# A change to a kernel

A Trainium2 kernel in Tile for eight cores. Each change is traced through the code before it is run; then its result is given, and at the end why.

## The inputs

From the reference program:

~~~python
kernel_name = 'mk_xattn_ffn_d1_seqx_r8_694b48'
~~~

The reference program's inputs, by name, type and shape, before any split over the cores:

~~~text
x: bfloat16 [8, 256, 128]
ctx_2048: bfloat16 [8, 512, 256]
L0_xattn_w_qkv: bfloat16 [384, 128]
L0_xattn_w_proj: bfloat16 [128, 128]
L0_xattn_b_proj: bfloat16 [128]
L0_ffn_conf_w: bfloat16 [8, 128]
L0_ffn_conf_b: bfloat16 [8]
L0_ffn_gate_w: bfloat16 [8, 512, 128]
L0_ffn_up_w: bfloat16 [8, 512, 128]
L0_ffn_down_w: bfloat16 [8, 128, 512]
L0_ffn_wealth: bfloat16 [8]
~~~

## The kernel

This version passes the check below.

~~~python
from concourse import bass, mybir
from concourse.masks import make_identity
F32 = mybir.dt.float32
BF = mybir.dt.bfloat16
ACT = mybir.ActivationFunctionType
ALU = mybir.AluOpType
AX = mybir.AxisListType
ENG = mybir.EngineType
SAFE = 60.0
GROUPS = [list(range(8))]
def input_shard_spec():
    d = ("core_a", "core_b", "hbm")
    return {
        "x": (d, None, None),
        "ctx_2048": (d, None, None),
        "L0_ffn_gate_w": (d, None, None),
        "L0_ffn_up_w": (d, None, None),
        "L0_ffn_down_w": (d, None, None),
    }
def kernel(tc, ins, outs):
    nc = tc.nc
    out = outs[0]
    x, ctx = ins["x"], ins["ctx_2048"]
    NI = 2
    with (
        tc.sbuf_pool(name="const", bufs=1) as cp,
        tc.sbuf_pool(name="work", bufs=3) as wp,
        tc.sbuf_pool(name="pexp", bufs=9) as pp,
        tc.psum_pool(name="psS", bufs=3) as psS,
        tc.psum_pool(name="psA", bufs=2) as psA,
    ):
        x_sb = cp.tile([128, 2, 128], BF, name="x_sb")
        wq_sb = cp.tile([128, 3, 128], BF, name="wq_sb")
        ctx_sb = cp.tile([128, 4, 256], BF, name="ctx_sb")
        nc.sync.dma_start(out=x_sb[:, 0, :], in_=x[0, 0:128, :])
        nc.sync.dma_start(out=wq_sb[:], in_=ins["L0_xattn_w_qkv"][:, :].rearrange("(t p) c -> p t c", p=128))
        nc.sync.dma_start(out=ctx_sb[:], in_=ctx[0].rearrange("(t p) c -> p t c", p=128))
        nc.sync.dma_start(out=x_sb[:, 1, :], in_=x[0, 128:256, :])
        gw_sb = cp.tile([128, 4, 128], BF, name="gw_sb")
        uw_sb = cp.tile([128, 4, 128], BF, name="uw_sb")
        dw_sb = cp.tile([128, 512], BF, name="dw_sb")
        nc.sync.dma_start(out=gw_sb[:], in_=ins["L0_ffn_gate_w"][0].rearrange("(t p) c -> p t c", p=128))
        nc.sync.dma_start(out=uw_sb[:], in_=ins["L0_ffn_up_w"][0].rearrange("(t p) c -> p t c", p=128))
        nc.sync.dma_start(out=dw_sb[:], in_=ins["L0_ffn_down_w"][0])
        wp_sb = cp.tile([128, 128], BF, name="wp_sb")
        nc.sync.dma_start(out=wp_sb[:], in_=ins["L0_xattn_w_proj"][:, :])
        cw_sb = cp.tile([8, 128], BF, name="cw_sb")
        nc.sync.dma_start(out=cw_sb[:], in_=ins["L0_ffn_conf_w"][:, :])
        bp_sb = cp.tile([128, 128], BF, name="bp_sb")
        nc.sync.dma_start(out=bp_sb[:], in_=ins["L0_xattn_b_proj"][:].partition_broadcast(128))
        cb_sb = cp.tile([1, 8], BF, name="cb_sb")
        nc.sync.dma_start(out=cb_sb[:], in_=ins["L0_ffn_conf_b"][:].unsqueeze(0))
        we_sb = cp.tile([128, 8], BF, name="we_sb")
        nc.sync.dma_start(out=we_sb[:], in_=ins["L0_ffn_wealth"][:].partition_broadcast(128))
        with tc.manual_schedule(engines={ENG.PE, ENG.Activation, ENG.DVE, ENG.Pool}):
            ident = cp.tile([128, 128], BF, name="ident")
            maskf = cp.tile([128, 16, 128], BF, name="maskf")
            msk = cp.tile([128, 16], BF, name="msk")
            warm = cp.tile([128, 512], BF, name="warm")
            epst = cp.tile([128, 1], F32, name="epst")
            ones1 = cp.tile([1, 128], BF, name="ones1")
            hwe = cp.tile([128, 8], F32, name="hwe")
            neghalf = cp.tile([128, 1], F32, name="neghalf")
            vx = cp.tile([128, 6, 16, 9], BF, name="vx")
            iota8 = cp.tile([128, 8], F32, name="iota8")
            nc.vector.memset(warm[:], 0.0)
            nc.vector.memset(epst[:], 1e-5)
            nc.gpsimd.memset(msk[:], 1.0)
            nc.gpsimd.affine_select(out=msk[:], in_=msk[:], pattern=[[-8, 16]], base=0, channel_multiplier=1, compare_op=ALU.is_ge, fill=0.0)
            nc.gpsimd.affine_select(out=msk[:], in_=msk[:], pattern=[[8, 16]], base=7, channel_multiplier=-1, compare_op=ALU.is_ge, fill=0.0)
            def mask_piece(i):
                nc.vector.tensor_copy(out=maskf[:, i * 4:i * 4 + 4, :], in_=msk[:, i * 4:i * 4 + 4].unsqueeze(2).to_broadcast([128, 4, 128]))
            make_identity(nc, ident[:])
            nc.gpsimd.memset(neghalf[:], -0.5)
            nc.gpsimd.memset(ones1[:], 1.0)
            nc.gpsimd.memset(vx[:, :, :, 8:9], 1.0)
            nc.gpsimd.iota(iota8[:], pattern=[[1, 8]], base=0, channel_multiplier=0, allow_small_or_imprecise_dtypes=True)
            def ln_stats(src, tag, act=False, mid=()):
                mid = list(mid)
                st = wp.tile([128, 6], F32, name="st", tag="st" + tag)
                mv = wp.tile([128, 2], F32, name="mv", tag="mv" + tag)
                rs = wp.tile([128, 1], F32, name="rs", tag="rs" + tag)
                nc.vector.bn_stats(out=st[:], in_=src)
                if mid:
                    mid.pop(0)()
                nc.vector.bn_aggr(out=mv[:], in_=st[:])
                if act:
                    nc.scalar.activation(out=rs[:], in_=mv[:, 1:2], func=ACT.Sqrt, bias=epst[:])
                    if mid:
                        mid.pop(0)()
                    nc.vector.reciprocal(out=rs[:], in_=rs[:])
                else:
                    nc.vector.tensor_scalar(out=mv[:, 1:2], in0=mv[:, 1:2], scalar1=1e-5, scalar2=None, op0=ALU.add)
                    nc.gpsimd.tensor_tensor(out=rs[:], in0=mv[:, 1:2], in1=neghalf[:], op=ALU.pow)
                    if mid:
                        mid.pop(0)()
                return mv, rs
            def ln_apply(src, dst, mv, rs):
                nc.vector.tensor_scalar(out=dst, in0=src, scalar1=mv[:, 0:1], scalar2=rs[:], op0=ALU.subtract, op1=ALU.mult)
            xn = cp.tile([128, 2, 128], BF, name="xn")
            wqT = cp.tile([128, 3, 128], BF, name="wqT")
            kT = cp.tile([128, 768], BF, name="kT")
            xnT = cp.tile([128, 256], BF, name="xnT")
            qT = cp.tile([128, 256], BF, name="qT")
            qblk = cp.tile([128, 2, 16, 128], BF, name="qblk")
            def warm_up(n):
                ps = psS.tile([128, 2, 512], F32, name="wps", tag="s")
                for i in range(n):
                    nc.tensor.matmul(ps[:, 0, :], warm[:, 0:128], warm[:], start=True, stop=True)
            def xn_transpose(t):
                ps = psA.tile([128, 128], BF, name="pst", tag="a")
                nc.tensor.transpose(ps[:], xn[:, t, :], ident[:])
                nc.vector.tensor_copy(out=xnT[:, t * 128:(t + 1) * 128], in_=ps[:])
            def q_proj(t):
                qk = psA.tile([128, 128], F32, name="qk", tag="a")
                nc.tensor.matmul(qk[:], wqT[:, 0, :], xnT[:, t * 128:(t + 1) * 128], start=True, stop=True)
                nc.vector.tensor_copy(out=qT[:, t * 128:(t + 1) * 128], in_=qk[:])
            def q_block(t, hq, eng):
                eng.tensor_tensor(
                    out=qblk[:, t, hq * 4:hq * 4 + 4, :],
                    in0=qT[:, t * 128:(t + 1) * 128].unsqueeze(1).to_broadcast([128, 4, 128]),
                    in1=maskf[:, hq * 4:hq * 4 + 4, :], op=ALU.mult)
            NOP = lambda: None
            warm_up(6)
            mask_piece(0)
            mask_piece(1)
            mv0, rs0 = ln_stats(x_sb[:, 0, :], "a", True, mid=[NOP, lambda: mask_piece(2)])
            nc.scalar.preload_act_table_set("exp_and_others")
            ln_apply(x_sb[:, 0, :], xn[:, 0, :], mv0, rs0)
            ps = psS.tile([128, 3, 128], BF, name="pst", tag="s")
            for t in range(3):
                nc.tensor.transpose(ps[:, t, :], wq_sb[:, t, :], ident[:])
            nc.vector.tensor_copy(out=wqT[:, 0, :], in_=ps[:, 0, :])
            mask_piece(3)
            xn_transpose(0)
            mv1, rs1 = ln_stats(x_sb[:, 1, :], "a", False)
            psk = psS.tile([128, 4, 128], BF, name="pst", tag="s")
            for t in range(4):
                nc.tensor.transpose(psk[:, t, :], ctx_sb[:, t, 0:128], ident[:])
            nc.scalar.copy(out=kT[:, 0:512], in_=psk[:].rearrange("p a b -> p (a b)"))
            nc.scalar.copy(out=wqT[:, 1:3, :], in_=ps[:, 1:3, :])
            q_proj(0)
            nc.gpsimd.tensor_copy(out=vx[:, 0:4, :, 0:8], in_=ctx_sb[:, :, 128:256].rearrange("p t (h d) -> p t h d", d=8))
            SC = 8 ** -0.5
            x1 = cp.tile([128, 2, 128], F32, name="x1")
            x2 = cp.tile([128, 2, 128], BF, name="x2")
            x2T = cp.tile([128, 256], BF, name="x2T")
            comb = cp.tile([128, 2, 8], F32, name="comb")
            xb = cp.tile([128, 2, 128], F32, name="xb")
            ob = cp.tile([128, 2, 128], BF, name="ob")
            wT = [cp.tile([128, 4, 128], BF, name=f"wT{j}") for j in range(3)]
            wall = [cp.tile([128, 8, 4, 128], BF, name=f"wall{j}") for j in range(3)]
            wpT = cp.tile([128, 128], BF, name="wpT")
            cwT = cp.tile([128, 8], BF, name="cwT")
            sps, pes = {}, {}
            def s_mm(g, mid=None, split=False):
                t, j = divmod(g, 12)
                if split:
                    sp = [psA.tile([128, 512], F32, name="sp1", tag="a") for _ in range(2)]
                    pes[g] = pp.tile([128, 2, 4, 128], BF, name="pe", tag="pe")
                else:
                    sps[g] = sp3 = psS.tile([128, 2, 512], F32, name="sp", tag="s")
                    sp = [sp3[:, b, :] for b in range(2)]
                for b in range(2):
                    kt, hq = divmod(2 * j + b, 4)
                    if mid:
                        mid(hq)
                    r = slice(hq * 32, hq * 32 + 32)
                    nc.tensor.matmul(sp[b][:], kT[r, kt * 128:(kt + 1) * 128],
                                     qblk[r, t, hq * 4:hq * 4 + 4, :].rearrange("p a b -> p (a b)"), start=True, stop=True)
                    if split:
                        nc.scalar.activation(out=pes[g][:, b].rearrange("p b c -> p (b c)"), in_=sp[b][:], func=ACT.Exp, scale=SC)
            def s_exp(g):
                sp = sps.pop(g)
                pes[g] = pe = pp.tile([128, 2, 4, 128], BF, name="pe", tag="pe")
                nc.scalar.activation(out=pe[:].rearrange("p a b c -> p a (b c)"), in_=sp[:], func=ACT.Exp, scale=SC)
            def pv_unit(o, pe, j):
                for b in range(2):
                    u = 2 * j + b
                    kt, hq = u // 4, u % 4
                    for hh in range(4):
                        h = hq * 4 + hh
                        nc.tensor.matmul(o[:, h, :], pe[:, b, hh, :], vx[:, kt, h, :],
                                         start=(u == 0 and hh == 0), stop=(kt == 5), skip_group_check=True)
            def self_x():
                xn_transpose(1)
            def self_kq():
                qk = psA.tile([128, 2, 256], F32, name="qk", tag="a")
                nc.tensor.matmul(qk[:, 0, :], wqT[:, 1, :], xnT[:], start=True, stop=True)
                nc.tensor.matmul(qk[:, 1, 0:128], wqT[:, 0, :], xnT[:, 128:256], start=True, stop=True)
                nc.vector.tensor_copy(out=kT[:, 512:768], in_=qk[:, 0, :])
                nc.vector.tensor_copy(out=qT[:, 128:256], in_=qk[:, 1, 0:128])
            def self_v():
                vs = psA.tile([128, 2, 128], F32, name="vs", tag="a")
                for t in range(2):
                    nc.tensor.matmul(vs[:, t, :], xnT[:, t * 128:(t + 1) * 128], wqT[:, 2, :], start=True, stop=True)
                nc.vector.tensor_copy(out=vx[:, 4:6, :, 0:8], in_=vs[:].rearrange("p t (h d) -> p t h d", d=8))
            def wtrans(j):
                srcw = (gw_sb, uw_sb, dw_sb)[j]
                ps = psA.tile([128, 4, 128], BF, name="pst", tag="a")
                for t in range(4):
                    s = srcw[:, t, :] if j < 2 else srcw[:, t * 128:(t + 1) * 128]
                    nc.tensor.transpose(ps[:, t, :], s, ident[:])
                nc.vector.tensor_copy(out=wT[j][:], in_=ps[:])
            def wgather(j):
                with tc.collective(replica_groups=GROUPS, shared_outs=[wall[j][:]], sems=1) as cc:
                    cc.remote_dma_broadcast_einops(
                        wall[j][:].rearrange("p r a b -> p r (a b)"), wT[j][:].rearrange("p a b -> p (a b)"), remote_sem=cc.sems[0], repeat="R p f -> S p R f")
                    cc.wait_inc(cc.sems[0], 16, acquire=[wall[j][:]])
            def small_trans():
                ps = psA.tile([128, 2, 128], BF, name="pst", tag="a")
                nc.tensor.transpose(ps[:, 0, :], wp_sb[:], ident[:])
                nc.tensor.transpose(ps[:, 1, 0:8], cw_sb[:], ident[0:8, 0:8])
                nc.vector.tensor_copy(out=wpT[:], in_=ps[:, 0, :])
                nc.vector.tensor_copy(out=cwT[:], in_=ps[:, 1, 0:8])
                nc.gpsimd.tensor_scalar(out=hwe[:], in0=we_sb[:], scalar1=0.5, scalar2=None, op0=ALU.mult)
                for t in range(2):
                    nc.gpsimd.tensor_tensor(out=xb[:, t, :], in0=x_sb[:, t, :], in1=bp_sb[:], op=ALU.add)
            def chain(t, o):
                S = {}
                def d0():
                    rd = wp.tile([128, 16], F32, name="rd")
                    nc.vector.reciprocal(out=rd[:], in_=o[:, :, 8])
                    S["a"] = a = wp.tile([128, 16, 8], BF, name="a")
                    nc.vector.tensor_tensor(out=a[:], in0=o[:, :, 0:8], in1=rd[:].unsqueeze(2).to_broadcast([128, 16, 8]), op=ALU.mult)
                def p1():
                    ps = psA.tile([128, 128], BF, name="pst", tag="a")
                    nc.tensor.transpose(ps[:], S["a"][:].rearrange("p h d -> p (h d)"), ident[:])
                    S["aT"] = aT = wp.tile([128, 128], BF, name="aT")
                    nc.vector.tensor_copy(out=aT[:], in_=ps[:])
                def p2a():
                    pj = psA.tile([128, 128], F32, name="pj", tag="a")
                    nc.tensor.matmul(pj[:], aT_fb[:, t * 128:(t + 1) * 128], wpT[:], start=True, stop=False)
                    nc.tensor.matmul(pj[:], S["aT"][:], wpT[:], start=False, stop=True)
                    nc.vector.tensor_tensor(out=x1[:, t, :], in0=pj[:], in1=xb[:, t, :], op=ALU.add)
                    S["st"] = st = wp.tile([128, 6], F32, name="st", tag="stb")
                    nc.vector.bn_stats(out=st[:], in_=x1[:, t, :])
                def p2b():
                    S["mv"] = mv = wp.tile([128, 2], F32, name="mv", tag="mvb")
                    S["rs"] = rs = wp.tile([128, 1], F32, name="rs", tag="rsb")
                    nc.vector.bn_aggr(out=mv[:], in_=S["st"][:])
                    nc.vector.tensor_scalar(out=mv[:, 1:2], in0=mv[:, 1:2], scalar1=1e-5, scalar2=None, op0=ALU.add)
                    nc.gpsimd.tensor_tensor(out=rs[:], in0=mv[:, 1:2], in1=neghalf[:], op=ALU.pow)
                def p2c():
                    ln_apply(x1[:, t, :], x2[:, t, :], S["mv"], S["rs"])
                def p3():
                    ps = psA.tile([128, 128], BF, name="pst", tag="a")
                    nc.tensor.transpose(ps[:], x2[:, t, :], ident[:])
                    nc.vector.tensor_copy(out=x2T[:, t * 128:(t + 1) * 128], in_=ps[:])
                def p4():
                    S["lg"] = lg = psA.tile([128, 8], F32, name="lg", tag="a")
                    nc.tensor.matmul(lg[:], ones1[:], cb_sb[:], start=True, stop=False)
                    nc.tensor.matmul(lg[:], x2T[:, t * 128:(t + 1) * 128], cwT[:], start=False, stop=True)
                def p5():
                    S["z"] = z = wp.tile([128, 8], F32, name="z")
                    nc.scalar.activation(out=z[:], in_=S["lg"][:], func=ACT.Tanh, scale=0.5)
                def p6a():
                    z = S["z"]
                    nc.vector.scalar_tensor_tensor(out=z[:], in0=z[:], scalar=1.0, in1=hwe[:], op0=ALU.add, op1=ALU.mult)
                    S["m8"] = m8 = wp.tile([128, 8], F32, name="m8")
                    nc.vector.max(out=m8[:], in_=z[:])
                def p6b():
                    z, m8 = S["z"], S["m8"]
                    S["dl"] = dl = wp.tile([128, 1], F32, name="dl")
                    nc.vector.tensor_tensor(out=dl[:], in0=m8[:, 0:1], in1=m8[:, 1:2], op=ALU.subtract)
                    i8 = wp.tile([128, 8], mybir.dt.uint32, name="i8")
                    nc.vector.max_index(i8[:], m8[:], z[:])
                    idf = wp.tile([128, 2], F32, name="idf")
                    nc.gpsimd.tensor_copy(out=idf[:], in_=i8[:, 0:2])
                    hot = [wp.tile([128, 8], F32, name=f"hot{i}") for i in range(2)]
                    for i in range(2):
                        nc.gpsimd.tensor_scalar(out=hot[i][:], in0=iota8[:], scalar1=idf[:, i:i + 1], scalar2=0.5, op0=ALU.is_equal, op1=ALU.mult)
                    S["sum"] = sm = wp.tile([128, 8], F32, name="sm")
                    S["dif"] = df = wp.tile([128, 8], F32, name="df")
                    nc.gpsimd.tensor_tensor(out=df[:], in0=hot[0][:], in1=hot[1][:], op=ALU.subtract)
                    nc.gpsimd.tensor_tensor(out=sm[:], in0=hot[0][:], in1=hot[1][:], op=ALU.add)
                def p7a():
                    nc.scalar.activation(out=S["dl"][:], in_=S["dl"][:], func=ACT.Tanh, scale=0.5)
                def p7b():
                    nc.vector.scalar_tensor_tensor(out=comb[:, t, :], in0=S["dif"][:], scalar=S["dl"][:], in1=S["sum"][:], op0=ALU.mult, op1=ALU.add)
                return dict(d0=d0, p1=p1, p2a=p2a, p2b=p2b, p2c=p2c, p3=p3, p4=p4, p5=p5, p6a=p6a, p6b=p6b, p7a=p7a, p7b=p7b)
            def f_gu(t, e):
                gu = psS.tile([128, 2, 4, 128], F32, name="gu", tag="s")
                for half in range(2):
                    for c in range(4):
                        nc.tensor.matmul(gu[:, half, c, :], wall[half][:, e, c, :], x2T[:, t * 128:(t + 1) * 128], start=True, stop=True)
                return gu
            F = {}
            def f_gu_(u):
                F[u] = {"gu": f_gu(*u)}
            def f_silu(u, tanh=False):
                F[u]["sil"] = sil = wp.tile([128, 4, 128], BF, name="sil")
                if tanh:
                    nc.scalar.activation(out=sil[:], in_=F[u]["gu"][:, 0], func=ACT.Tanh, scale=0.5)
                else:
                    nc.scalar.activation(out=sil[:], in_=F[u]["gu"][:, 0], func=ACT.Silu)
            def f_mul(u, tanh=False):
                gu, sil = F[u]["gu"], F[u]["sil"]
                F[u]["hh"] = hh = wp.tile([128, 4, 128], BF, name="hh")
                if tanh:
                    th = wp.tile([128, 4, 128], BF, name="th")
                    nc.vector.scalar_tensor_tensor(out=th[:], in0=sil[:], scalar=1.0, in1=gu[:, 0], op0=ALU.add, op1=ALU.mult)
                    nc.vector.scalar_tensor_tensor(out=hh[:], in0=gu[:, 1], scalar=0.5, in1=th[:], op0=ALU.mult, op1=ALU.mult)
                else:
                    nc.vector.tensor_tensor(out=hh[:], in0=gu[:, 1], in1=sil[:], op=ALU.mult)
            def f_down(u):
                t, e = u
                F[u]["dn"] = dn = psA.tile([128, 128], F32, name="dn", tag="a")
                for c in range(4):
                    nc.tensor.matmul(dn[:], F[u]["hh"][:, c, :], wall[2][:, e, c, :], start=(c == 0), stop=(c == 3))
            def f_acc(u):
                t, e = u
                dn = F.pop(u)["dn"]
                if e < 6:
                    sc = wp.tile([128, 128], F32, name="sc")
                    if t == 1 or e >= NI:
                        nc.scalar.activation(out=sc[:], in_=dn[:], func=ACT.Copy, scale=comb[:, t, e:e + 1])
                    else:
                        nc.vector.tensor_scalar(out=sc[:], in0=dn[:], scalar1=comb[:, t, e:e + 1], scalar2=None, op0=ALU.mult)
                    nc.gpsimd.tensor_tensor(out=x1[:, t, :], in0=sc[:], in1=x1[:, t, :], op=ALU.add)
                else:
                    nc.vector.scalar_tensor_tensor(
                        out=(x1 if e < 7 else ob)[:, t, :], in0=dn[:], scalar=comb[:, t, e:e + 1], in1=x1[:, t, :], op0=ALU.mult, op1=ALU.add)
            every = cp.tile([128, 2, 8, 128], BF, name="every")
            def send(t):
                with tc.collective(replica_groups=GROUPS, shared_outs=[every[:, t]], sems=1) as cc:
                    cc.remote_dma_broadcast_einops(every[:, t], ob[:, t, :], remote_sem=cc.sems[0], repeat="R p f -> S p R f")
                    cc.wait_inc(cc.sems[0], 16, acquire=[every[:, t]])
                nc.sync.dma_start(out=out[:, t * 128:(t + 1) * 128, :].rearrange("b p c -> p b c"), in_=every[:, t])
            sq = cp.tile([128, 1024], BF, name="sq")
            nmax = cp.tile([16, 4], F32, name="nmax")
            okt = cp.tile([16, 2], BF, name="okt")
            flag = cp.tile([1, 1], mybir.dt.int32, name="flag")
            af = cp.tile([128, 2, 16, 8], BF, name="af")
            aT_fb = cp.tile([128, 256], BF, name="aT_fb")
            def sq_ctx():
                nc.vector.tensor_tensor(out=sq[:, 0:512], in0=kT[:, 0:512], in1=kT[:, 0:512], op=ALU.mult)
            def sq_self():
                nc.gpsimd.memset(okt[:, 1:2], 1.0)
                nc.gpsimd.memset(aT_fb[:], 0.0)
                nc.vector.tensor_tensor(out=sq[:, 512:768], in0=kT[:, 512:768], in1=kT[:, 512:768], op=ALU.mult)
                nc.vector.tensor_tensor(out=sq[:, 768:1024], in0=qT[:], in1=qT[:], op=ALU.mult)
            def norm_ctx():
                pn = psA.tile([16, 512], F32, name="pn", tag="a")
                nc.tensor.matmul(pn[:], msk[:], sq[:, 0:512], start=True, stop=True)
                nc.vector.tensor_reduce(out=nmax[:, 0:1], in_=pn[:], axis=AX.X, op=ALU.max)
            def norm_self():
                pn = psA.tile([16, 2, 256], F32, name="pn", tag="a")
                nc.tensor.matmul(pn[:].rearrange("p a b -> p (a b)"), msk[:], sq[:, 512:1024], start=True, stop=True)
                nc.vector.tensor_reduce(out=nmax[:, 1:3], in_=pn[:], axis=AX.X, op=ALU.max)
                nc.vector.tensor_tensor(out=nmax[:, 3:4], in0=nmax[:, 0:1], in1=nmax[:, 1:2], op=ALU.max)
                nc.vector.tensor_tensor(out=nmax[:, 3:4], in0=nmax[:, 3:4], in1=nmax[:, 2:3], op=ALU.mult)
                nc.vector.tensor_scalar(out=okt[:, 0:1], in0=nmax[:, 3:4], scalar1=8.0 * SAFE * SAFE, scalar2=None, op0=ALU.is_le)
            pfs = {}
            def norm_count():
                pfs[0] = pf = psA.tile([1, 1], F32, name="pf", tag="a")
                nc.tensor.matmul(pf[:], okt[:, 0:1], okt[:, 1:2], start=True, stop=True)
            def norm_flag():
                nc.vector.tensor_scalar(out=flag[:], in0=pfs[0][:], scalar1=15.5, scalar2=None, op0=ALU.is_lt)
            def true_max_attention():
                for hq in range(4):
                    q_block(1, hq, nc.vector)
                for t in range(2):
                    with tc.For_i(0, 16) as h:
                        ql = qblk[:, t, bass.ds(h, 1), :].rearrange("p a b -> p (a b)")
                        sp = psS.tile([128, 2, 512], F32, name="sp", tag="s")
                        sf = sp[:].rearrange("p a b -> p (a b)")
                        nc.tensor.matmul(sf[:, 0:512], ql, kT[:, 0:512], start=True, stop=True)
                        nc.tensor.matmul(sf[:, 512:768], ql, kT[:, 512:768], start=True, stop=True)
                        nm = wp.tile([128, 1], F32, name="nm")
                        nc.vector.tensor_reduce(out=nm[:], in_=sf[:, 0:768], axis=AX.X, op=ALU.max)
                        nc.vector.tensor_scalar(out=nm[:], in0=nm[:], scalar1=-SC, scalar2=None, op0=ALU.mult)
                        pq = wp.tile([128, 768], BF, name="pq")
                        nc.scalar.activation(out=pq[:], in_=sf[:, 0:768], func=ACT.Exp, scale=SC, bias=nm[:])
                        pt = psA.tile([128, 6, 128], BF, name="pt", tag="a")
                        for kt in range(6):
                            nc.tensor.transpose(pt[:, kt, :], pq[:, kt * 128:(kt + 1) * 128], ident[:])
                        pT = wp.tile([128, 6, 128], BF, name="pT")
                        nc.vector.tensor_copy(out=pT[:], in_=pt[:])
                        of = sf[:, 768:777]
                        for kt in range(6):
                            nc.tensor.matmul(of, pT[:, kt, :], vx[:, kt, bass.ds(h, 1), :].rearrange("p a b -> p (a b)"), start=(kt == 0), stop=(kt == 5))
                        rf = wp.tile([128, 1], F32, name="rf")
                        nc.vector.reciprocal(out=rf[:], in_=of[:, 8:9])
                        nc.vector.tensor_scalar(out=af[:, t, bass.ds(h, 1), :].rearrange("p a b -> p (a b)"), in0=of[:, 0:8], scalar1=rf[:], scalar2=None, op0=ALU.mult)
                    pt = psA.tile([128, 128], BF, name="pt", tag="a")
                    nc.tensor.transpose(pt[:], af[:, t].rearrange("p h d -> p (h d)"), ident[:])
                    nc.vector.tensor_copy(out=aT_fb[:, t * 128:(t + 1) * 128], in_=pt[:])
                nc.vector.memset(kT[:], 0.0)
                nc.vector.memset(qblk[:], 0.0)
                nc.vector.memset(vx[:, :, :, 0:8], 0.0)
                for pe in pes.values():
                    nc.vector.memset(pe[:], 1.0)
                for o in O.values():
                    nc.vector.memset(o[:], 0.0)
                for sp in sps.values():
                    nc.vector.memset(sp[:], 0.0)
            qb = lambda hq: q_block(0, hq, nc.vector)
            def qb_first(hq):
                qb(hq)
                if hq == 1:
                    ln_apply(x_sb[:, 1, :], xn[:, 1, :], mv1, rs1)
            def qb_one(hq):
                q_block(1, hq, nc.vector)
            def do_if():
                fv = nc.values_load(flag[0:1, 0:1], min_val=0, max_val=1, skip_runtime_bounds_check_because="only whether it is zero is used")
                with tc.If(fv, preferred_fallthrough_block=False):
                    true_max_attention()
            O = {}
            def pv(g):
                t, j = divmod(g, 12)
                if j == 0:
                    O[t] = psA.tile([128, 16, 9], F32, name="o", tag="a")
                pv_unit(O[t], pes.pop(g), j)
            C = {}
            def ch(t, n):
                def f():
                    if t not in C:
                        C[t] = chain(t, O[t])
                    C[t][n]()
                return f
            def fn(f, *a):
                return lambda: f(*a)
            u0, u1, u2, u3 = (0, 0), (0, 1), (0, 2), (0, 3)
            items = {
                0: [self_kq, sq_self],
                1: [norm_ctx],
                2: [norm_self, self_v, fn(wtrans, 0), fn(wgather, 0)],
                3: [fn(pv, 0), fn(pv, 1), norm_count, norm_flag],
                4: [fn(pv, 2), fn(pv, 3)],
                5: [do_if, fn(wtrans, 1), fn(wgather, 1), fn(qb_one, 0), fn(qb_one, 1)],
                6: [fn(pv, 4), fn(pv, 5), fn(wtrans, 2), fn(wgather, 2), fn(qb_one, 2), fn(qb_one, 3)],
                7: [fn(pv, 6)],
                8: [fn(pv, 7), small_trans],
                9: [fn(pv, 8)],
                10: [fn(pv, 9)],
                11: [fn(pv, 10)],
                12: [fn(pv, 11), ch(0, "d0")],
                13: [ch(0, "p1"), fn(pv, 12)],
                14: [ch(0, "p2a"), ch(0, "p2b"), fn(pv, 13)],
                15: [ch(0, "p2c"), fn(pv, 14)],
                16: [fn(pv, 15)],
                17: [ch(0, "p3"), fn(pv, 16)],
                18: [ch(0, "p4"), fn(f_gu_, u0), fn(pv, 17)],
                19: [ch(0, "p5"), fn(f_silu, u0, True), fn(f_mul, u0, True), fn(pv, 18)],
                20: [ch(0, "p6a"), ch(0, "p6b"), fn(pv, 19), fn(f_gu_, u1)],
                21: [ch(0, "p7a"), fn(pv, 20), fn(f_down, u0), ch(0, "p7b"), fn(f_acc, u0)],
                22: [fn(f_silu, u1, True), fn(f_mul, u1, True), fn(pv, 21)],
                23: [fn(pv, 22), fn(f_gu_, u2), fn(f_down, u1), fn(pv, 23), ch(1, "d0"), fn(f_acc, u1)],
            }
            s_mm(0, qb_first, split=True)
            s_mm(1, qb)
            sq_ctx()
            xn_transpose(1)
            s_mm(2)
            for g in range(24):
                if g > 0:
                    s_exp(g)
                if 3 <= g + 2 < 24 and g >= 1:
                    s_mm(g + 2)
                for f in items[g]:
                    f()
            units = [(0, e) for e in range(NI, 8)] + [(1, e) for e in range(8)]
            n = len(units)
            f_silu(units[0])
            f_gu_(units[1])
            ch(1, "p1")()
            f_gu_(units[2])
            pre = {1: ["p2a"]}
            post = {1: ["p2b"], 2: ["p2c"], 3: ["p3"], 4: ["p6a"], 5: ["p6b"], 6: [], 7: ["p7b"]}
            late = {3: "p4"}
            act = {4: "p5", 6: "p7a"}
            for k in range(n + 1):
                if k + 1 < n:
                    f_silu(units[k + 1])
                if k in act:
                    ch(1, act[k])()
                if k < n:
                    for c in pre.get(k, ()):
                        ch(1, c)()
                    f_mul(units[k])
                if k >= 1:
                    f_down(units[k - 1])
                for c in post.get(k, ()):
                    ch(1, c)()
                if k >= 1:
                    f_acc(units[k - 1])
                    if units[k - 1][1] == 7:
                        send(units[k - 1][0])
                    if k + 2 < n:
                        f_gu_(units[k + 2])
                if k in late:
                    ch(1, late[k])()
~~~

## The check

Each version is built for the chip and then run in the instruction-level simulator with its race detector on. The run must end, and the outputs must be finite and agree with the reference within bounds. A version can fail by a data race, a semaphore race, a deadlock, NaN or inf, wrong values, a read of memory that it has not written, or a refusal by the build. The simulator fills memory that was never written with NaN and refuses most reads of bytes that still belong to an earlier tile. Tile gives a tile its slot at its first write; tiles of one tag take their slots in the order in which the code first writes them, while other ready work may be reordered; a deadlock over slots is found when the kernel is built.

## Change 1, to the kernel above

~~~diff
--- before.py
+++ after.py
@@ -21,7 +21,8 @@
     nc = tc.nc
     out = outs[0]
     x, ctx = ins["x"], ins["ctx_2048"]
-    NI = 2
+    NI = 4
+    WARM = range(14, 20)
     with (
         tc.sbuf_pool(name="const", bufs=1) as cp,
         tc.sbuf_pool(name="work", bufs=3) as wp,
@@ -54,7 +55,6 @@
         nc.sync.dma_start(out=we_sb[:], in_=ins["L0_ffn_wealth"][:].partition_broadcast(128))
         with tc.manual_schedule(engines={ENG.PE, ENG.Activation, ENG.DVE, ENG.Pool}):
             ident = cp.tile([128, 128], BF, name="ident")
-            maskf = cp.tile([128, 16, 128], BF, name="maskf")
             msk = cp.tile([128, 16], BF, name="msk")
             warm = cp.tile([128, 512], BF, name="warm")
             epst = cp.tile([128, 1], F32, name="epst")
@@ -65,12 +65,12 @@
             iota8 = cp.tile([128, 8], F32, name="iota8")
             nc.vector.memset(warm[:], 0.0)
             nc.vector.memset(epst[:], 1e-5)
+            wqm = cp.tile([128, 544], BF, name="wqm")
+            nc.vector.memset(wqm[:], 0.0)
+            make_identity(nc, ident[:])
             nc.gpsimd.memset(msk[:], 1.0)
             nc.gpsimd.affine_select(out=msk[:], in_=msk[:], pattern=[[-8, 16]], base=0, channel_multiplier=1, compare_op=ALU.is_ge, fill=0.0)
             nc.gpsimd.affine_select(out=msk[:], in_=msk[:], pattern=[[8, 16]], base=7, channel_multiplier=-1, compare_op=ALU.is_ge, fill=0.0)
-            def mask_piece(i):
-                nc.vector.tensor_copy(out=maskf[:, i * 4:i * 4 + 4, :], in_=msk[:, i * 4:i * 4 + 4].unsqueeze(2).to_broadcast([128, 4, 128]))
-            make_identity(nc, ident[:])
             nc.gpsimd.memset(neghalf[:], -0.5)
             nc.gpsimd.memset(ones1[:], 1.0)
             nc.gpsimd.memset(vx[:, :, :, 8:9], 1.0)
@@ -102,7 +102,7 @@
             kT = cp.tile([128, 768], BF, name="kT")
             xnT = cp.tile([128, 256], BF, name="xnT")
             qT = cp.tile([128, 256], BF, name="qT")
-            qblk = cp.tile([128, 2, 16, 128], BF, name="qblk")
+            qblk = cp.tile([128, 2, 4, 128], BF, name="qblk")
             def warm_up(n):
                 ps = psS.tile([128, 2, 512], F32, name="wps", tag="s")
                 for i in range(n):
@@ -111,35 +111,33 @@
                 ps = psA.tile([128, 128], BF, name="pst", tag="a")
                 nc.tensor.transpose(ps[:], xn[:, t, :], ident[:])
                 nc.vector.tensor_copy(out=xnT[:, t * 128:(t + 1) * 128], in_=ps[:])
-            def q_proj(t):
-                qk = psA.tile([128, 128], F32, name="qk", tag="a")
-                nc.tensor.matmul(qk[:], wqT[:, 0, :], xnT[:, t * 128:(t + 1) * 128], start=True, stop=True)
-                nc.vector.tensor_copy(out=qT[:, t * 128:(t + 1) * 128], in_=qk[:])
-            def q_block(t, hq, eng):
-                eng.tensor_tensor(
-                    out=qblk[:, t, hq * 4:hq * 4 + 4, :],
-                    in0=qT[:, t * 128:(t + 1) * 128].unsqueeze(1).to_broadcast([128, 4, 128]),
-                    in1=maskf[:, hq * 4:hq * 4 + 4, :], op=ALU.mult)
+            def q_block(t, ps, fills):
+                for j in range(4):
+                    nc.tensor.matmul(ps(j), wqm[:, j * 128:(j + 1) * 128], xnT[:, t * 128:(t + 1) * 128], start=True, stop=True)
+                fills()
             NOP = lambda: None
             warm_up(6)
-            mask_piece(0)
-            mask_piece(1)
-            mv0, rs0 = ln_stats(x_sb[:, 0, :], "a", True, mid=[NOP, lambda: mask_piece(2)])
+            mv0, rs0 = ln_stats(x_sb[:, 0, :], "a", True)
             nc.scalar.preload_act_table_set("exp_and_others")
-            ln_apply(x_sb[:, 0, :], xn[:, 0, :], mv0, rs0)
             ps = psS.tile([128, 3, 128], BF, name="pst", tag="s")
             for t in range(3):
                 nc.tensor.transpose(ps[:, t, :], wq_sb[:, t, :], ident[:])
-            nc.vector.tensor_copy(out=wqT[:, 0, :], in_=ps[:, 0, :])
-            mask_piece(3)
-            xn_transpose(0)
-            mv1, rs1 = ln_stats(x_sb[:, 1, :], "a", False)
+            ln_apply(x_sb[:, 0, :], xn[:, 0, :], mv0, rs0)
+            nc.vector.tensor_copy(
+                out=wqm[:].rearrange("p (j x) -> p j x", x=136)[:, :, 0:128].rearrange("p j (a b) -> p j a b", b=32)[:, :, :, 0:8],
+                in_=ps[:, 0, :].rearrange("p (a j d) -> p j a d", j=4, d=8))
             psk = psS.tile([128, 4, 128], BF, name="pst", tag="s")
             for t in range(4):
                 nc.tensor.transpose(psk[:, t, :], ctx_sb[:, t, 0:128], ident[:])
             nc.scalar.copy(out=kT[:, 0:512], in_=psk[:].rearrange("p a b -> p (a b)"))
-            nc.scalar.copy(out=wqT[:, 1:3, :], in_=ps[:, 1:3, :])
-            q_proj(0)
+            xn_transpose(0)
+            psq = psS.tile([128, 2, 512], F32, name="psq", tag="s")
+            def q_fill0():
+                for b, e in ((0, nc.vector.tensor_copy), (1, nc.scalar.copy)):
+                    e(out=qblk[:, 0, 2 * b:2 * b + 2, :], in_=psq[:, b, 0:256].rearrange("p (j c) -> p j c", c=128))
+            q_block(0, lambda j: psq[:, j // 2, (j % 2) * 128:(j % 2) * 128 + 128], q_fill0)
+            nc.vector.tensor_copy(out=wqT[:], in_=ps[:])
+            mv1, rs1 = ln_stats(x_sb[:, 1, :], "a", False)
             nc.gpsimd.tensor_copy(out=vx[:, 0:4, :, 0:8], in_=ctx_sb[:, :, 128:256].rearrange("p t (h d) -> p t h d", d=8))
             SC = 8 ** -0.5
             x1 = cp.tile([128, 2, 128], F32, name="x1")
@@ -153,23 +151,16 @@
             wpT = cp.tile([128, 128], BF, name="wpT")
             cwT = cp.tile([128, 8], BF, name="cwT")
             sps, pes = {}, {}
-            def s_mm(g, mid=None, split=False):
+            def s_mm(g):
                 t, j = divmod(g, 12)
-                if split:
-                    sp = [psA.tile([128, 512], F32, name="sp1", tag="a") for _ in range(2)]
-                    pes[g] = pp.tile([128, 2, 4, 128], BF, name="pe", tag="pe")
-                else:
-                    sps[g] = sp3 = psS.tile([128, 2, 512], F32, name="sp", tag="s")
-                    sp = [sp3[:, b, :] for b in range(2)]
+                sps[g] = sp = psS.tile([128, 2, 512], F32, name="sp", tag="s")
+                if g in WARM:
+                    nc.tensor.matmul(sp[:, 0, :], warm[:, 0:128], warm[:], start=True, stop=True)
                 for b in range(2):
                     kt, hq = divmod(2 * j + b, 4)
-                    if mid:
-                        mid(hq)
                     r = slice(hq * 32, hq * 32 + 32)
-                    nc.tensor.matmul(sp[b][:], kT[r, kt * 128:(kt + 1) * 128],
-                                     qblk[r, t, hq * 4:hq * 4 + 4, :].rearrange("p a b -> p (a b)"), start=True, stop=True)
-                    if split:
-                        nc.scalar.activation(out=pes[g][:, b].rearrange("p b c -> p (b c)"), in_=sp[b][:], func=ACT.Exp, scale=SC)
+                    nc.tensor.matmul(sp[:, b, :], kT[r, kt * 128:(kt + 1) * 128],
+                                     qblk[r, t, :, :].rearrange("p a b -> p (a b)"), start=True, stop=True)
             def s_exp(g):
                 sp = sps.pop(g)
                 pes[g] = pe = pp.tile([128, 2, 4, 128], BF, name="pe", tag="pe")
@@ -187,9 +178,12 @@
             def self_kq():
                 qk = psA.tile([128, 2, 256], F32, name="qk", tag="a")
                 nc.tensor.matmul(qk[:, 0, :], wqT[:, 1, :], xnT[:], start=True, stop=True)
-                nc.tensor.matmul(qk[:, 1, 0:128], wqT[:, 0, :], xnT[:, 128:256], start=True, stop=True)
+                nc.tensor.matmul(qk[:, 1, :], wqT[:, 0, :], xnT[:], start=True, stop=True)
                 nc.vector.tensor_copy(out=kT[:, 512:768], in_=qk[:, 0, :])
-                nc.vector.tensor_copy(out=qT[:, 128:256], in_=qk[:, 1, 0:128])
+                nc.vector.tensor_copy(out=qT[:], in_=qk[:, 1, :])
+            def self_q1():
+                psq = psA.tile([128, 4, 128], F32, name="psq", tag="a")
+                q_block(1, lambda j: psq[:, j, :], lambda: nc.vector.tensor_copy(out=qblk[:, 1], in_=psq[:]))
             def self_v():
                 vs = psA.tile([128, 2, 128], F32, name="vs", tag="a")
                 for t in range(2):
@@ -289,6 +283,10 @@
             def f_gu_(u):
                 F[u] = {"gu": f_gu(*u)}
             def f_silu(u, tanh=False):
+                if tanh:
+                    F[u]["gp"] = gp = wp.tile([128, 4, 128], BF, name="gp")
+                    gu = F[u]["gu"]
+                    nc.vector.scalar_tensor_tensor(out=gp[:], in0=gu[:, 0], scalar=0.5, in1=gu[:, 1], op0=ALU.mult, op1=ALU.mult)
                 F[u]["sil"] = sil = wp.tile([128, 4, 128], BF, name="sil")
                 if tanh:
                     nc.scalar.activation(out=sil[:], in_=F[u]["gu"][:, 0], func=ACT.Tanh, scale=0.5)
@@ -298,9 +296,7 @@
                 gu, sil = F[u]["gu"], F[u]["sil"]
                 F[u]["hh"] = hh = wp.tile([128, 4, 128], BF, name="hh")
                 if tanh:
-                    th = wp.tile([128, 4, 128], BF, name="th")
-                    nc.vector.scalar_tensor_tensor(out=th[:], in0=sil[:], scalar=1.0, in1=gu[:, 0], op0=ALU.add, op1=ALU.mult)
-                    nc.vector.scalar_tensor_tensor(out=hh[:], in0=gu[:, 1], scalar=0.5, in1=th[:], op0=ALU.mult, op1=ALU.mult)
+                    nc.vector.scalar_tensor_tensor(out=hh[:], in0=sil[:], scalar=1.0, in1=F[u]["gp"][:], op0=ALU.add, op1=ALU.mult)
                 else:
                     nc.vector.tensor_tensor(out=hh[:], in0=gu[:, 1], in1=sil[:], op=ALU.mult)
             def f_down(u):
@@ -358,11 +354,11 @@
             def norm_flag():
                 nc.vector.tensor_scalar(out=flag[:], in0=pfs[0][:], scalar1=15.5, scalar2=None, op0=ALU.is_lt)
             def true_max_attention():
-                for hq in range(4):
-                    q_block(1, hq, nc.vector)
                 for t in range(2):
                     with tc.For_i(0, 16) as h:
-                        ql = qblk[:, t, bass.ds(h, 1), :].rearrange("p a b -> p (a b)")
+                        ql_t = wp.tile([128, 128], BF, name="ql")
+                        nc.vector.tensor_tensor(out=ql_t[:], in0=qT[:, t * 128:(t + 1) * 128], in1=msk[:, bass.ds(h, 1)].to_broadcast([128, 128]), op=ALU.mult)
+                        ql = ql_t[:]
                         sp = psS.tile([128, 2, 512], F32, name="sp", tag="s")
                         sf = sp[:].rearrange("p a b -> p (a b)")
                         nc.tensor.matmul(sf[:, 0:512], ql, kT[:, 0:512], start=True, stop=True)
@@ -395,13 +391,6 @@
                     nc.vector.memset(o[:], 0.0)
                 for sp in sps.values():
                     nc.vector.memset(sp[:], 0.0)
-            qb = lambda hq: q_block(0, hq, nc.vector)
-            def qb_first(hq):
-                qb(hq)
-                if hq == 1:
-                    ln_apply(x_sb[:, 1, :], xn[:, 1, :], mv1, rs1)
-            def qb_one(hq):
-                q_block(1, hq, nc.vector)
             def do_if():
                 fv = nc.values_load(flag[0:1, 0:1], min_val=0, max_val=1, skip_runtime_bounds_check_because="only whether it is zero is used")
                 with tc.If(fv, preferred_fallthrough_block=False):
@@ -421,55 +410,52 @@
                 return f
             def fn(f, *a):
                 return lambda: f(*a)
-            u0, u1, u2, u3 = (0, 0), (0, 1), (0, 2), (0, 3)
+            us = [(0, e) for e in range(8)]
             items = {
-                0: [self_kq, sq_self],
-                1: [norm_ctx],
-                2: [norm_self, self_v, fn(wtrans, 0), fn(wgather, 0)],
-                3: [fn(pv, 0), fn(pv, 1), norm_count, norm_flag],
-                4: [fn(pv, 2), fn(pv, 3)],
-                5: [do_if, fn(wtrans, 1), fn(wgather, 1), fn(qb_one, 0), fn(qb_one, 1)],
-                6: [fn(pv, 4), fn(pv, 5), fn(wtrans, 2), fn(wgather, 2), fn(qb_one, 2), fn(qb_one, 3)],
-                7: [fn(pv, 6)],
+                0: [lambda: ln_apply(x_sb[:, 1, :], xn[:, 1, :], mv1, rs1), fn(wtrans, 0), fn(wgather, 0), self_x],
+                1: [fn(wtrans, 1), fn(wgather, 1), self_kq],
+                2: [fn(wtrans, 2), fn(wgather, 2), sq_ctx, sq_self, self_q1],
+                3: [norm_ctx, self_v],
+                4: [norm_self, fn(pv, 0), fn(pv, 1)],
+                5: [fn(pv, 2), fn(pv, 3), norm_count, norm_flag],
+                6: [fn(pv, 4)],
+                7: [do_if, fn(pv, 5), fn(pv, 6)],
                 8: [fn(pv, 7), small_trans],
                 9: [fn(pv, 8)],
                 10: [fn(pv, 9)],
                 11: [fn(pv, 10)],
                 12: [fn(pv, 11), ch(0, "d0")],
-                13: [ch(0, "p1"), fn(pv, 12)],
-                14: [ch(0, "p2a"), ch(0, "p2b"), fn(pv, 13)],
-                15: [ch(0, "p2c"), fn(pv, 14)],
-                16: [fn(pv, 15)],
-                17: [ch(0, "p3"), fn(pv, 16)],
-                18: [ch(0, "p4"), fn(f_gu_, u0), fn(pv, 17)],
-                19: [ch(0, "p5"), fn(f_silu, u0, True), fn(f_mul, u0, True), fn(pv, 18)],
-                20: [ch(0, "p6a"), ch(0, "p6b"), fn(pv, 19), fn(f_gu_, u1)],
-                21: [ch(0, "p7a"), fn(pv, 20), fn(f_down, u0), ch(0, "p7b"), fn(f_acc, u0)],
-                22: [fn(f_silu, u1, True), fn(f_mul, u1, True), fn(pv, 21)],
-                23: [fn(pv, 22), fn(f_gu_, u2), fn(f_down, u1), fn(pv, 23), ch(1, "d0"), fn(f_acc, u1)],
+                13: [ch(0, "p1"), fn(pv, 12), ch(0, "p2a"), ch(0, "p2b")],
+                14: [ch(0, "p2c"), fn(pv, 13)],
+                15: [ch(0, "p3"), fn(pv, 14), ch(0, "p4"), fn(f_gu_, us[0])],
+                16: [ch(0, "p5"), fn(f_silu, us[0], True), ch(0, "p6a"), fn(f_mul, us[0], True), ch(0, "p6b"), fn(pv, 15)],
+                17: [ch(0, "p7a"), fn(f_gu_, us[1]), fn(pv, 16), ch(0, "p7b"), fn(f_down, us[0]), fn(f_acc, us[0])],
+                18: [fn(f_silu, us[1], True), fn(f_mul, us[1], True), fn(pv, 17)],
+                19: [fn(f_gu_, us[2]), fn(pv, 18), fn(f_down, us[1]), fn(f_acc, us[1])],
+                20: [fn(f_silu, us[2], True), fn(f_mul, us[2], True), fn(pv, 19)],
+                21: [fn(f_gu_, us[3]), fn(pv, 20), fn(f_down, us[2]), fn(f_acc, us[2])],
+                22: [fn(f_silu, us[3], True), fn(f_mul, us[3], True), fn(pv, 21)],
+                23: [fn(pv, 22), fn(f_gu_, us[4]), fn(pv, 23), ch(1, "d0"), fn(f_down, us[3]), fn(f_acc, us[3])],
             }
-            s_mm(0, qb_first, split=True)
-            s_mm(1, qb)
-            sq_ctx()
-            xn_transpose(1)
-            s_mm(2)
+            s_mm(0)
+            s_mm(1)
             for g in range(24):
-                if g > 0:
-                    s_exp(g)
-                if 3 <= g + 2 < 24 and g >= 1:
+                s_exp(g)
+                if g + 2 < 24:
                     s_mm(g + 2)
                 for f in items[g]:
                     f()
             units = [(0, e) for e in range(NI, 8)] + [(1, e) for e in range(8)]
             n = len(units)
             f_silu(units[0])
+            ch(1, "p1")()
             f_gu_(units[1])
-            ch(1, "p1")()
+            ch(1, "p2a")()
             f_gu_(units[2])
-            pre = {1: ["p2a"]}
-            post = {1: ["p2b"], 2: ["p2c"], 3: ["p3"], 4: ["p6a"], 5: ["p6b"], 6: [], 7: ["p7b"]}
-            late = {3: "p4"}
-            act = {4: "p5", 6: "p7a"}
+            pre = {}
+            post = {0: ["p2b"], 1: ["p2c"], 2: ["p3"], 4: ["p6a"], 5: ["p6b"], 6: ["p7b"]}
+            late = {2: "p4"}
+            act = {3: "p5", 6: "p7a"}
             for k in range(n + 1):
                 if k + 1 < n:
                     f_silu(units[k + 1])
~~~

### Trace

1. The diff, in its own order.
 - `NI` goes from 2 to 4, and `WARM = range(14, 20)` is new.
 - `maskf` and `mask_piece` go. `wqm` [128,544] BF appears with a DVE memset, and `make_identity` moves earlier.
 - `qblk` shrinks to [128,2,4,128]. `q_block` becomes four PE matmuls plus a `fills` callback.
 - The prologue is reordered: a strided copy into `wqm`, and a `psq` tile of tag "s".
 - `s_mm` loses `split` and `mid`, and gains a warm matmul for `g in WARM`.
 - `self_kq` computes all of `qT`. `self_q1` is new (tag "a").
 - `f_silu` with `tanh` writes a new tile `gp` from `gu[:, 0]` and `gu[:, 1]`. `f_mul` reads `gp`.
 - The fallback builds `ql_t` from `qT` and `msk`.
 - `items` is rewritten, and `pre`, `post`, `late`, `act` are shifted.

2. Does `wqm` hold the masked weights? The write lands at j*136 + a*32 + d, which equals j*128 + (a*32 + 8j + d). For j=0, a=0 the columns are 0..7. For j=2, a=1 they are 304..311, which is block 2, column 48..55. For j=3, a=3 the last is 408+96+7 = 511, inside block 3 and below 544. The source `(a j d)` gives column a*32+8j+d, the same row of q. The memset supplies zeros elsewhere, on DVE ahead of the copy. The contents are right.

3. Does `qblk` fit the score matmul? For hq=1, `r` is 32:64. Block j holds head 4+j in rows 32+8j..39+8j and zeros in the other rows of that slice. Output columns (j, query) match `pe[:, b, hh, :]` with `h = hq*4+hh`. The values agree.

4. Could the fills of `psq` collide? Matmuls j=0,1 write bank 0 of the tile and j=2,3 write bank 1. DVE copies `psq[:, 0, 0:256]` and ScalarE copies `psq[:, 1, 0:256]`, so the banks differ. Each matmul has `start=True` on disjoint columns and nothing accumulates: the Trainium skill's page "PSUM — Partial Sum Buffer" says the start flag clears bits, not data.

5. Tag "s", three slots of two banks: `wps`, `ps`, `psk`, `psq`, then sp0, sp1. The last readers of `ps` and `psk`, the `wqT` copy and the `kT` copy, and the fills of `psq` are all written before sp0. At g=15 sp16, sp17 and gu0 are live. sp18 at g=16 follows `s_exp(16)`, and gu1 at g=17 follows the readers of gu0 in item 16. At the end gu4, gu5 and gu6 hold the three slots, and the next gu comes at k=1 after `f_mul(units[0])`. No cycle appears.

6. Tag "a", two slots: `O[0]` stays from item 4 to `d0` in item 12, and `O[1]` from item 13 to 23. Every other tile there is read out before the next is written, except `dn` in the trip k=2 of the tail, which is still held when p3 writes its `pst`; `O[1]` is gone by then. `lg` of p4 (item 15) is read by p5 in item 16, before `dn` in item 17. This closes.

7. The WARM matmul writes `sp[:, 0, :]`, and the real b=0 matmul overwrites the same 512 columns with `start=True`. Both are on PE, whose matmuls complete in program order, so nothing leaks. `qblk[:, 1]` is written in item 2, before sp12 at g=10. `kT[:, 512:768]` is written in item 1, before sp8 at g=6. `vx[:, 4:6]` is written in item 3, before `pv(8)` in item 9.

8. The fallback: `qT` is complete after item 1, and `msk[:, bass.ds(h, 1)]` broadcasts one column over 128 queries. At item 7 `pes` holds 5, 6, 7 and `sps` holds 8, 9, leaving one "s" slot for the loop. `O[0]` leaves one "a" slot for `pt`. This fits.

9. Is the operand set of `gp` legal? The line is `nc.vector.scalar_tensor_tensor(out=gp[:], in0=gu[:, 0], scalar=0.5, in1=gu[:, 1], ...)`. `gu` is `psS.tile([128, 2, 4, 128], F32, ...)`, so both tensor inputs lie in PSUM: bank 0 and bank 1 of one slot. The skill's PSUM page states that a VectorE instruction may take at most one tensor input from PSUM, and that silicon reads a second one as zeros. The exemptions, pointer scalars and two match-value pairs, do not cover this. The old lines mixed `sil` with `gu[:, 0]`, and `gu[:, 1]` with `th`: one PSUM input each. The new one breaks the rule for us[0] to us[3] on every schedule. On silicon `gp` would be zero and those four experts would vanish for t=0.

10. Is `comb[:, 1]` ready when the tail uses it? With NI=4, units[0..3] are (0,4)..(0,7), units[4] is (1,0), and n=12. At k=5 `f_acc(units[4])` runs `activation(..., scale=comb[:, t, e:e + 1])` with t=1, e=0. The only writer of `comb[:, 1]` is p7b, which `post` places at k=6, after p7a in `act[6]`. Before the change units[6] was (1,0), accumulated at k=7 after `post[7]` = p7b. Now the read precedes the write by one trip, so it is a read of memory that the kernel has not written.

11. The rest of the tail: p3 at `post[2]` precedes `f_gu_(units[4])` in the same trip. p4 in `late[2]` precedes p5 in `act[3]`. p6a at k=4 and p6b at k=5 follow in order. Only `comb` is late.

12. Two certain faults stand. The double PSUM operand is a broken operand rule, visible when the instruction is built. The unwritten `comb[:, 1, 0:1]` can show only when the program runs, as a read of memory that it has not written. The printed lines do not show whether the builder enforces the operand rule. If it does not, the read of unwritten memory is the fault that remains. The forecast is a refusal at build over the two PSUM inputs of `gp`, with the read of unwritten `comb[:, 1, 0:1]` as the next candidate.

Verdict before the run: the build refuses it (chance of passing: 4 in 100).

### Result

The version was refused by the build.

~~~text
AssertionError: scalar_tensor_tensor: in0 and in1 cannot both be in PSUM; an instruction reads at most one non-scalar input from PSUM (copy one to SBUF first)
~~~

## Trying a fix

Step 9 found this refusal: in0 `gu[:, 0]` and in1 `gu[:, 1]` of `gp` are both PSUM. A repair can stage one operand in SBUF. Step 10's early read of `comb[:, 1]` would surface next; p6b, p7a and p7b must each move one stage earlier.

~~~diff
--- before.py
+++ after.py
@@ -287,5 +287,6 @@
                     F[u]["gp"] = gp = wp.tile([128, 4, 128], BF, name="gp")
                     gu = F[u]["gu"]
-                    nc.vector.scalar_tensor_tensor(out=gp[:], in0=gu[:, 0], scalar=0.5, in1=gu[:, 1], op0=ALU.mult, op1=ALU.mult)
+                    nc.vector.tensor_scalar(out=gp[:], in0=gu[:, 0], scalar1=0.5, scalar2=None, op0=ALU.mult)
+                    nc.vector.tensor_tensor(out=gp[:], in0=gu[:, 1], in1=gp[:], op=ALU.mult)
                 F[u]["sil"] = sil = wp.tile([128, 4, 128], BF, name="sil")
                 if tanh:
@@ -454,7 +455,7 @@
             f_gu_(units[2])
             pre = {}
-            post = {0: ["p2b"], 1: ["p2c"], 2: ["p3"], 4: ["p6a"], 5: ["p6b"], 6: ["p7b"]}
+            post = {0: ["p2b"], 1: ["p2c"], 2: ["p3"], 4: ["p6a", "p6b"], 5: ["p7b"]}
             late = {2: "p4"}
-            act = {3: "p5", 6: "p7a"}
+            act = {3: "p5", 5: "p7a"}
             for k in range(n + 1):
                 if k + 1 < n:
~~~

Each `gp` instruction now has one PSUM input, and the product stays ahead of the tanh. At k=5, p7a and p7b precede `f_acc(units[4])`, the first reader of `comb[:, 1]`; p6b at k=4 supplies their inputs. No tile is added. The extra BF rounding in `gp` is small. The remaining risk is another fault in the rewritten prologue or the fallback loop, which the refusal may have hidden. Chance of passing: 82 in 100.

The patched version passed the check.

The run confirms that the two patched parts together pass; neither hunk was tested alone, and the patched version was not run on a chip. The patch cures the fault: one `gp` operand is now staged in SBUF. It gives up the single fused instruction for `gp` and adds a BF rounding. In the cause, "p6b, p7a and p7b must each move" is false: `post[5] = ["p6b", "p7a", "p7b"]` would also precede `f_acc(units[4])`.

## Why change 1 failed

The deciding rule is in the message, and the Trainium skill's page "PSUM — Partial Sum Buffer" states the same limit for VectorE. Before the change, `th` took `sil` from SBUF and `gu[:, 0]`, then `hh` took `gu[:, 1]` and `th` from SBUF, so each instruction had one PSUM input. The new `post` and `act` lines play no part in the refusal.

On a chip. The build refuses this version, so no program exists and nothing reaches a chip.

The trace in hindsight. The forecast was right, and step 9 decided it. Step 12 left open whether the builder enforces the operand rule; the message settles that it does. The late write of step 10 recounts correctly from the code, but its outcome was not run, since the build stopped first. The patched version does not have it: `p7a` in `act[5]` and `p7b` in `post[5]` both come before `f_acc(units[4])` in the trip k=5.

To carry over. When a change refactors VectorE arithmetic on matmul output, check the memory of each tensor input of every new instruction, and refuse two in PSUM even when they are slices of one tile. When a constant such as `NI` shortens a unit list, recompute the trip at which each scheduled producer meets its first reader.
